# A change to a kernel

A Trainium2 kernel in raw Bass. Each change is traced through the code before it is run; then its result is given, and at the end why.

## The inputs

The reference program's inputs, by name, type and shape:

~~~text
x: float32 [32, 256, 256]
ctx_1024: float32 [32, 256, 256]
L0_attn_norm_w: float32 [256]
L0_attn_norm_b: float32 [256]
L0_attn_qkv_w: float32 [768, 256]
L0_attn_qkv_b: float32 [768]
L0_attn_proj_w: float32 [256, 256]
L0_attn_proj_b: float32 [256]
L0_xattn_ifgate_w: float32 [16, 768]
L0_xattn_ifgate_b: float32 [16]
L0_xattn_outnorm_w: float32 [256]
L0_ffn_router_w: float32 [8, 256]
L0_ffn_w1: float32 [8, 512, 256]
L0_ffn_b1: float32 [8, 512]
L0_ffn_w2: float32 [8, 256, 512]
L0_ffn_b2: float32 [8, 256]
L1_attn_time_mix_k: float32 [1, 1, 256]
L1_attn_time_mix_v: float32 [1, 1, 256]
L1_attn_time_mix_r: float32 [1, 1, 256]
L1_attn_time_decay: float32 [256]
L1_attn_time_first: float32 [256]
L1_attn_Wk: float32 [256, 256]
L1_attn_Wv: float32 [256, 256]
L1_attn_Wr: float32 [256, 256]
L1_attn_Wo: float32 [256, 256]
L1_xattn_Wq: float32 [256, 256]
L1_xattn_bq: float32 [256]
L1_xattn_Wk: float32 [256, 256]
L1_xattn_bk: float32 [256]
L1_xattn_Wv: float32 [256, 256]
L1_xattn_bv: float32 [256]
L1_xattn_Wo: float32 [256, 256]
L1_xattn_bo: float32 [256]
L1_ffn_W_in: float32 [256, 1024]
L1_ffn_b_in: float32 [1024]
L1_ffn_W_out: float32 [1024, 256]
L1_ffn_b_out: float32 [256]
~~~

## The kernel

This version passes the check below. Parts that the changes do not touch are left out, as marked.

~~~python
import concourse.bass as bass
from concourse import mybir
from contextlib import ExitStack
FP = mybir.dt.float32
BF = mybir.dt.bfloat16
ALU = mybir.AluOpType
ACT = mybir.ActivationFunctionType
AX = mybir.AxisListType
B, S, D = 32, 256, 256
P = 128
NT = B * S // P
TB = S // P
DC = D // P
PAIR = 2
TRIPS = B // PAIR
EPS = 1e-5
def batch_of(i, p):
    return i * PAIR + (p + 1)
class Chain:
    def __init__(self, eng, sem, per=0, trip=0, before=0):
        self.eng, self.sem, self.base, self.per, self.n = eng, sem, trip * per + before, per, 0
    def did(self, ins):
        self.n += 1
        ins.then_inc(self.sem, 1)
        return self
    def see(self):
        self.eng.wait_ge(self.sem, self.base + self.n)
    def end(self):
        assert self.n == self.per, (self.sem, self.n, self.per)
# ... lines 30 to 34 left out
    def sem(name):
        held.append(nc.alloc_semaphore(prefix + name))
        return held[-1]
# ... lines 38 to 42 left out
        sem = signals(nc, ctx, "ld_")
# ... lines 44 to 69 left out
        sem = signals(nc, ctx, tag)
        root, done = sem("_root"), sem("_steps")
# ... lines 72 to 84 left out
            ch.did(nc.vector.tensor_tensor(var[:], t["bn"][:, :, 2], t["bn"][:, :, 5], ALU.add)).see()
# ... lines 86 to 92 left out
def update_stats(nc, t, tile, took_wait):
    nc.vector.sem_inc(took_wait, 1)
    for c in range(TB):
        nc.vector.bn_stats(t["bn"][:, bass.ds(tile + c, 1), :].rearrange("p o s -> p (o s)"),
                           t["X"][:, bass.ds(tile + c, 1), :].rearrange("p o d -> p (o d)"))
# ... lines 98 to 100 left out
        sem = signals(nc, ctx, "a_")
        sb = lambda n, shape, dt=FP: ctx.enter_context(nc.sbuf_tensor("a_" + n, shape, dt))
        wqk, wv, wproj = sb("wqk", [P, DC, 2 * D]), sb("wv", [P, DC, D]), sb("wproj", [P, DC, D])
        bqk, bproj = sb("bqk", [P, 2 * D]), sb("bproj", [P, D])
        cols = sb("cols", [P, 3, DC])
        var2, r2 = sb("var2", [P, NT]), sb("r2", [P, NT])
        r12, gain, shift = sb("r12", [P, NT]), sb("gain", [P, NT]), sb("shift", [P, NT])
# ... lines 108 to 111 left out
        top = sb("top", [P, PAIR, DC])
# ... lines 113 to 118 left out
        w_in, root = sem("w_in"), sem("root")
        z_ready, zT_ready, hT_ready = sem("z"), sem("zT"), sem("hT")
        qk_raw, qk_ready, v_raw, v_ready = sem("qk_raw"), sem("qk"), sem("v_raw"), sem("v")
        sc_raw, ntop_ready, e_ready = sem("sc_raw"), sem("ntop"), sem("e")
        eT_raw, eT_ready, rsum_ready = sem("eT_raw"), sem("eT"), sem("rsum")
        a_raw, a_ready, o_raw, x_done = sem("a_raw"), sem("a"), sem("o_raw"), sem("x_done")
        res_scaled, res_ready, v_steps = sem("res_scaled"), sem("res"), sem("v_steps")
        took_wait = sem("took_wait")
        zB, qB, vB = (lambda p: bank[4 * p]), (lambda p: (bank[4 * p + 1], bank[4 * p + 2])), (lambda p: bank[4 * p + 3])
        ONCE, PER = 7, 2
# ... lines 129 to 146 left out
            def turned(i):
                for p in range(PAIR):
                    act.wait_ge(zT_ready, batch_of(i, p))
                    for c in range(DC):
                        nc.scalar.activation(hT[p][:, c, :], zB(p)[:, c * S:(c + 1) * S], ACT.Identity,
                                             bias=cols[:, 1, c:c + 1], scale=cols[:, 0, c:c + 1]).then_inc(hT_ready, 1)
# ... lines 153 to 178 left out
            def turn(i):
                for p in range(PAIR):
                    pe.wait_ge(z_ready, batch_of(i, p) * TB)
                    for c in range(DC):
                        for n in range(TB):
                            last = nc.tensor.transpose(zB(p)[:, c * S + n * P:c * S + (n + 1) * P],
                                                       z[p][:, n, c * P:(c + 1) * P], t["ident"][:])
                    last.then_inc(zT_ready, 1)
# ... lines 187 to 222 left out
            def project(i):
                for p in range(PAIR):
                    pe.wait_ge(a_ready, batch_of(i, p) * DC)
                    for n in range(TB):
                        for q in range(DC):
                            last = nc.tensor.matmul(vB(p)[:, n * D:(n + 1) * D], aT[p][:, q, n * P:(n + 1) * P], wproj[:, q, :],
                                                    start=q == 0, stop=q == DC - 1)
                    last.then_inc(o_raw, 1)
# ... lines 231 to 241 left out
            one.did(nc.vector.tensor_tensor(var2[:], var2[:], t["rstd"][:], ALU.mult))
            dve.wait_ge(root, 1)
            one.did(nc.vector.reciprocal(r2[:], r2[:])); one.see()
            one.did(nc.vector.tensor_tensor(r12[:], r2[:], t["rstd"][:], ALU.mult))
            one.did(nc.vector.tensor_scalar(gain[:], t["rstd"][:], 1.0, None, ALU.add))
            one.did(nc.vector.tensor_tensor(shift[:], t["mean"][:], t["rstd"][:], ALU.mult)); one.see()
# ... lines 248 to 251 left out
            def normalise(i):
                for p in range(PAIR):
                    tile = (i * PAIR + p) * TB
                    for c in range(TB):
                        nc.vector.tensor_scalar(z[p][:, c, :], t["X"][:, bass.ds(tile + c, 1), :].rearrange("p o d -> p (o d)"),
                                                t["mean"][:, bass.ds(tile + c, 1)], r12[:, bass.ds(tile + c, 1)],
                                                ALU.subtract, ALU.mult).then_inc(z_ready, 1)
# ... lines 259 to 262 left out
                        nc.vector.tensor_scalar(res[p][:, c, :], t["X"][:, bass.ds(tile + c, 1), :].rearrange("p o d -> p (o d)"),
                                                gain[:, bass.ds(tile + c, 1)], shift[:, bass.ds(tile + c, 1)],
                                                ALU.mult, ALU.add).then_inc(res_scaled, 1)
# ... lines 266 to 282 left out
            def add(i):
                for p in range(PAIR):
                    tile = (i * PAIR + p) * TB
                    dve.wait_ge(o_raw, batch_of(i, p))
                    dve.wait_ge(res_ready, batch_of(i, p))
                    nc.vector.tensor_tensor(t["X"][:, bass.ds(tile, TB), :], vB(p)[:].rearrange("p (c k) -> p c k", c=TB),
                                            res[p][:], ALU.add).then_inc(x_done, 1)
                    dve.wait_ge(x_done, batch_of(i, p) + PAIR)
                    update_stats(nc, t, tile, took_wait)
# ... lines 292 to 310 left out
        sem = signals(nc, ctx, "g_")
        sb = lambda n, shape, dt=FP: ctx.enter_context(nc.sbuf_tensor("g_" + n, shape, dt))
        LANES = range(LANES4)
# ... lines 314 to 318 left out
        w_in, gc_ready, z_ready, zT_raw, qT_ready, pre_raw, pre_ready = (sem(n) for n in ("w_in", "gc", "z", "zT", "qT", "pre_raw", "pre"))
        c_in = [sem(f"c_in{j}") for j in LANES]
        T, G = (lambda j: bank[4 + j]), bank[0]
        halves = lambda b: b[:].rearrange("p (c s) -> p c s", c=DC)
# ... lines 323 to 339 left out
                        nc.vector.tensor_scalar(z[j][:, c, :], t["X"][:, bass.ds(tile + c, 1), :].rearrange("p o d -> p (o d)"),
                                                t["mean"][:, bass.ds(tile + c, 1)], t["rstd"][:, bass.ds(tile + c, 1)],
                                                ALU.subtract, ALU.mult).then_inc(z_ready, 1)
# ... lines 343 to 377 left out
        sem = signals(nc, ctx, "m_")
        sb = lambda n, shape, dt=FP: ctx.enter_context(nc.sbuf_tensor("m_" + n, shape, dt))
        bias, rows_ = sb("bias", [P, 2]), s["rows"]
        keep, penalty = sb("keep", [P, GROUPS, S]), sb("penalty", [P, GROUPS, S])
        cum = sb("cum", [P, GROUPS, S])
        pre, g, top, m = s["pre"], s["g"], s["top"], s["m"]
        flat = lambda a: a.rearrange("p g s -> p (g s)")
        c_in, steps, tanh_done, exp_done, ln_done = (sem(n) for n in ("c_in", "steps", "tanh", "exp", "ln"))
# ... lines 386 to 420 left out
        sb = lambda n, shape, dt=FP: ctx.enter_context(nc.sbuf_tensor("b_" + n, shape, dt))
# ... lines 422 to 431 left out
        sem = signals(nc, ctx, "b_")
        sb = lambda n, shape, dt=FP: ctx.enter_context(nc.sbuf_tensor("b_" + n, shape, dt))
        LANES, JOBS, LAG, RING = range(LANES4), LANES4 * HEADS, 2, 4
# ... lines 435 to 447 left out
        decay = [sb(f"decay{k}", [P, COLS]) for k in range(RING)]
# ... lines 449 to 452 left out
        ss, den, rden, rden2, rms, scale = small
# ... lines 454 to 458 left out
        SC, DD, O, T, MT = (bank[0], bank[1]), (bank[2], bank[3]), (bank[4], bank[5]), bank[6], bank[7]
        halves = lambda b: b[:].rearrange("p (c s) -> p c s", c=DC)
        SETUP, GROUP_OPS = 4, 1 + LANES4 + HEADS
        PER = 6 * LANES4
# ... lines 463 to 491 left out
            def values(g, j):
                pool.wait_ge(c_in[j % 2], arrived(g, j))
                nc.gpsimd.sem_inc(took_pool_wait, 1)
                nc.gpsimd.tensor_copy(v[j % 2][:, :, :, 0:HD], cn[j % 2][:].rearrange("p n (h e) -> p n h e", h=HEADS)).then_inc(v_ready, 1)
# ... lines 496 to 587 left out
                                last = nc.tensor.transpose(MT[:, c * P:(c + 1) * P], gm[:, c * P:(c + 1) * P], t["ident"][:])
# ... lines 589 to 613 left out
                    nc.vector.tensor_scalar(z[j % 2][:, c, :], t["X"][:, bass.ds(tile + c, 1), :].rearrange("p o d -> p (o d)"),
                                            t["mean"][:, bass.ds(tile + c, 1)], t["rstd"][:, bass.ds(tile + c, 1)],
                                            ALU.subtract, ALU.mult).then_inc(z_ready, 1)
# ... lines 617 to 632 left out
            def add(g, j):
                tile = (g * LANES4 + j) * TB
                x = t["X"][:, bass.ds(tile, TB), :]
                dve.wait_ge(y_ready, lane_count(g, j))
                nc.vector.tensor_tensor(x, y[:].rearrange("p n h e -> p n (h e)"), x, ALU.add).then_inc(x_done, 1)
                dve.wait_ge(x_done, lane_count(g, j))
                update_stats(nc, t, tile, took_wait)
# ... lines 640 to 645 left out
                    nc.vector.tensor_scalar(right[:, h, :], col("top"), s["rows"][:, 2 + h:3 + h], s["rows"][:, 2 + HEADS + h:3 + HEADS + h],
                                            ALU.mult, ALU.add).then_inc(group, 1)
# ... lines 648 to 673 left out
EX, EF = 8, 512
EFC = EF // P
GROUP_ROWS = 2 * P
# ... lines 677 to 681 left out
def layer0_experts(nc, t, d, bank):
    ctx = ExitStack()
    with ctx:
        sb = lambda n, shape, dt=FP: ctx.enter_context(nc.sbuf_tensor("c_" + n, shape, dt))
        s = {"place": sb("place", [P, NT, CHOSEN]), "prob": sb("prob", [P, NT, CHOSEN]), "slot": sb("slot", [P, CHOSEN, NT], mybir.dt.uint32),
             "expert": sb("expert", [P, SLOT_GROUPS], mybir.dt.int32), "last": sb("last", [P, EX], mybir.dt.int32),
             "rows": nc.dram_tensor("slot_rows", (SLOT_GROUPS * GROUP_ROWS, D), FP).ap(), "y": nc.dram_tensor("slot_y", (SLOT_GROUPS * GROUP_ROWS, D), FP).ap()}
# ... lines 689 to 693 left out
def choose_experts(nc, t, d, bank, s):
    ctx = ExitStack()
    with ctx:
        sem = signals(nc, ctx, "cr_")
        sb = lambda n, shape, dt=FP: ctx.enter_context(nc.sbuf_tensor("cr_" + n, shape, dt))
        TT, WIDE = 4, 4 * P
# ... lines 700 to 705 left out
        H, L = bank[0:DC], bank[DC]
# ... lines 707 to 735 left out
            def normalise(i):
                for n in range(TT):
                    nc.vector.tensor_scalar(z[:, n, :], t["X"][:, bass.ds(i * TT + n, 1), :].rearrange("p o d -> p (o d)"),
                                            t["mean"][:, bass.ds(i * TT + n, 1)], t["rstd"][:, bass.ds(i * TT + n, 1)],
                                            ALU.subtract, ALU.mult).then_inc(z_ready, 1)
# ... lines 741 to 762 left out
def place_slots(nc, t, d, bank, s):
    ctx = ExitStack()
    with ctx:
# ... lines 766 to 770 left out
        both, scan = sb("both", [P, NT, EX]), [sb(f"scan{k}", [P, NT, EX]) for k in range(2)]
        above = sb("above", [P, EX, MAX_GROUPS])
        groups, end, base, lastf = sb("groups", [P, EX]), sb("end", [P, EX]), sb("base", [P, EX]), sb("lastf", [P, EX])
# ... lines 774 to 776 left out
        w_in, both_ready, ranked, steps, exp_ready, last_ready, zero_ready, tail_done, end_done = (
            sem(n) for n in ("w_in", "both", "ranked", "steps", "exp", "last", "zero", "tail_done", "end_done"))
        RANK, TOTAL = bank[0], bank[1]
        flat = lambda a: a[:].rearrange("p n e -> p (n e)")
# ... lines 781 to 851 left out
def fill_slots(nc, t, d, s):
    ctx = ExitStack()
    with ctx:
        sem = signals(nc, ctx, "cf_")
        sb = lambda n, shape, dt=FP: ctx.enter_context(nc.sbuf_tensor("cf_" + n, shape, dt))
        Q = 4
        z, slot = [sb(f"z{q}", [P, D]) for q in range(Q)], [sb(f"slot{q}", [P, CHOSEN], mybir.dt.uint32) for q in range(Q)]
        z_ready, took_wait, sent = sem("z"), sem("took_wait"), [sem(f"sent{q}") for q in range(Q)]
# ... lines 860 to 871 left out
        def _(dve):
            def normalise(i, q, first=False):
                n = i * Q + q
                if not first:
                    dve.wait_ge(sent[q], i * (16 * CHOSEN))
                nc.vector.tensor_copy(slot[q][:], s["slot"][:, :, bass.ds(n, 1)].rearrange("p k o -> p (k o)"))
                nc.vector.tensor_scalar(z[q][:], t["X"][:, bass.ds(n, 1), :].rearrange("p o d -> p (o d)"),
                                        t["mean"][:, bass.ds(n, 1)], t["rstd"][:, bass.ds(n, 1)],
                                        ALU.subtract, ALU.mult).then_inc(z_ready, 1)
# ... lines 881 to 885 left out
def run_experts(nc, t, d, bank, s):
    ctx = ExitStack()
    with ctx:
# ... lines 889 to 893 left out
        zT = [sb(f"zT{k}", [P, DC, GROUP_ROWS]) for k in range(2)]
# ... lines 895 to 897 left out
        zT_raw, zT_ready, h_raw, h_ready, y_raw, y_ready = (sem(n) for n in ("zT_raw", "zT", "h_raw", "h", "y_raw", "y"))
        T, H, Y = bank[0], (bank[1:3], bank[3:5]), bank[5:7]
# ... lines 900 to 925 left out
        def _(pe):
# ... lines 927 to 929 left out
            def turn(j, k, i):
                pe.wait_ge(rows_in[k], (i + 1) * 16)
                pe.wait_ge(zT_ready, j) if not isinstance(j, int) or j > 0 else None
                for c in range(DC):
                    for n in range(GROUP_TILES):
                        last = nc.tensor.transpose(T[:, (c * GROUP_TILES + n) * P:(c * GROUP_TILES + n + 1) * P], rows[k][:, n, c * P:(c + 1) * P], t["ident"][:])
                last.then_inc(zT_raw, 1)
# ... lines 937 to 945 left out
            def down(j, k, i):
                e = number(pe, j)
                pe.wait_ge(h_ready, (j + 1) * EFC)
                pe.wait_ge(y_ready, j - 1) if not isinstance(j, int) or j > 1 else None
# ... lines 950 to 974 left out
        def _(act):
            act.wait_ge(w_in, 16 * len(LOADS))
            nc.scalar.preload_act_table(ACT.Gelu)
            with act.Fori(0, HALF) as i:
                for k in range(2):
                    e = number(act, i * 2 + k)
                    for f in range(EFC):
                        if f % 2 == 0:
                            act.wait_ge(h_raw, i * 4 + (2 * k + f // 2 + 5))
                        nc.scalar.activation(h[k][:, f, :], H[k][f // 2][:, (f % 2) * GROUP_ROWS:(f % 2 + 1) * GROUP_ROWS], ACT.Gelu,
                                             bias=b1[:, bass.ds(e, 1), f:f + 1].rearrange("p o f -> p (o f)")).then_inc(h_ready, 1)
        @block.vector
        def _(dve):
            dve.wait_ge(w_in, 16 * len(LOADS))
            def turned(j, k):
                dve.wait_ge(zT_raw, j + 3)
                nc.vector.tensor_copy(zT[k][:], T[:].rearrange("p (c r) -> p c r", c=DC)).then_inc(zT_ready, 1)
            def output(j, k, i, first=False):
                e = number(dve, j)
                dve.wait_ge(y_raw, j + 1)
                if not first:
                    dve.wait_ge(y_out[k], i * 16)
                nc.vector.tensor_tensor(y[k][:], Y[k][:].rearrange("p (n d) -> p n d", n=GROUP_TILES),
                                        b2[:, bass.ds(e, 1), :].to_broadcast([P, GROUP_TILES, D]), ALU.add).then_inc(y_ready, 1)
            turned(0, 0)
            turned(1, 1)
            turned(2, 0)
            output(0, 0, 0, True)
            turned(3, 1)
            output(1, 1, 0, True)
            with dve.Fori(1, HALF - 1) as i:
                turned(i * 2 + 2, 0)
                output(i * 2, 0, i)
                turned(i * 2 + 3, 1)
                output(i * 2 + 1, 1, i)
            output(SLOT_GROUPS - 2, 0, HALF - 1)
            output(SLOT_GROUPS - 1, 1, HALF - 1)
def collect_slots(nc, t, s):
    ctx = ExitStack()
    with ctx:
        sem = signals(nc, ctx, "cc_")
        sb = lambda n, shape, dt=FP: ctx.enter_context(nc.sbuf_tensor("cc_" + n, shape, dt))
        Q = 4
        y = [[sb(f"y{q}_{k}", [P, D]) for k in range(CHOSEN)] for q in range(Q)]
        slot = [sb(f"slot{q}", [P, CHOSEN], mybir.dt.uint32) for q in range(Q)]
        added, done, slot_ready, took_wait = (sem(n) for n in ("added", "done", "slot", "took_wait"))
# ... lines 1021 to 1023 left out
        def _(pool):
            with pool.Fori(0, NT // Q) as i:
                for q in range(Q):
                    pool.wait_ge(slot_ready, i * Q + (q + 1))
                    nc.gpsimd.sem_inc(took_wait, 1)
# ... lines 1029 to 1031 left out
        def _(dve):
            def ask(i, q):
                nc.vector.tensor_copy(slot[q][:], s["slot"][:, :, bass.ds(i * Q + q, 1)].rearrange("p k o -> p (k o)")).then_inc(slot_ready, 1)
            def add(i, ask_next):
                x = lambda q: t["X"][:, bass.ds(i * Q + q, 1), :].rearrange("p o d -> p (o d)")
                weight = lambda q, k: s["prob"][:, bass.ds(i * Q + q, 1), k:k + 1].rearrange("p o k -> p (o k)")
                for q in range(Q):
                    dve.wait_ge(y_in[q], (i + 1) * (16 * CHOSEN))
                    nc.vector.scalar_tensor_tensor(x(q), y[q][0][:], weight(q, 0), x(q), ALU.mult, ALU.add).then_inc(added, 1)
                    dve.wait_ge(added, i * Q + (q + 1))
                    nc.vector.scalar_tensor_tensor(x(q), y[q][1][:], weight(q, 1), x(q), ALU.mult, ALU.add).then_inc(done, 1)
                    dve.wait_ge(done, i * Q + (q + 1))
                    if ask_next:
                        ask(i + 1, q)
                    if q % TB == TB - 1:
                        update_stats(nc, t, i * Q + q - (TB - 1), took_wait)
            for q in range(Q):
                ask(0, q)
            with dve.Fori(0, NT // Q - 1) as i:
                add(i, True)
            add(NT // Q - 1, False)
def layer1_rwkv(nc, t, d, bank):
    ctx = ExitStack()
# ... lines 1055 to 1291 stand in the diff
        sem = signals(nc, ctx, "e_")
        sb = lambda n, shape, dt=FP: ctx.enter_context(nc.sbuf_tensor("e_" + n, shape, dt))
        XH, QUADS, SLOTS, RING = 16, 4, 6, 8
        XD = D // XH
        SIDES = range(3)
        wq, wk, wv, wo = (sb("w" + m, [P, DC, D]) for m in "qkvo")
        cols = sb("cols", [P, 3, DC])
        mask = sb("mask", [P, 2])
        bo = sb("bo", [P, D])
        bq4, bkm = sb("bq4", [P, DC]), sb("bkm", [P, 2, DC])
        z, zT = sb("z", [P, TB, D]), sb("zT", [P, DC, S])
        cT = [sb(f"cT{k}", [P, DC, S]) for k in SIDES]
        qT = [sb(f"qT{k}", [P, DC, S]) for k in SIDES]
        kT = [sb(f"kT{k}", [P, 2, DC, S]) for k in SIDES]
        vx = [sb(f"vx{k}", [P, TB, XH, 32]) for k in SIDES]
        low = [sb(f"low{k}", [P, TB, S]) for k in range(RING)]
# ... lines 1308 to 1312 left out
        names = ("w_in", "setup", "z", "zT", "q", "k", "v", "neg", "ln", "low", "st", "u", "rec", "cn", "oT", "bo", "x_done", "took_wait", "took_pool_wait", "consts")
        (w_in, setup, z_ready, zT_ready, q_ready, k_ready, v_ready, neg_ready, ln_ready, low_ready, st_ready, u_ready, rec_ready,
         cn_ready, oT_ready, bo_added, x_done, took_wait, took_pool_wait, consts) = (sem(n) for n in names)
# ... lines 1316 to 1318 left out
        halves = lambda b: b[:].rearrange("p (c s) -> p c s", c=DC)
        block = ctx.enter_context(nc.Block())
        W_LOADS, SETUP, CONSTS = 7, 2 * len(SIDES), 3
        EXTRA = {0: (("start_z", 6),), 2: (("pv3_before", 7), ("start_q", 6)), 4: (("end_u0", 7), ("end_u1", 6)),
# ... lines 1323 to 1326 left out
        class Batch:
            def __init__(self, trip, side):
                self.trip, self.side, self.n = trip, side, trip * 3 + side
            def next(self):
                return Batch(self.trip, self.side + 1) if self.side < 2 else Batch(self.trip + 1, 0)
            def last(self):
                return Batch(self.trip, self.side - 1) if self.side else Batch(self.trip - 1, 2)
            def head(self, k):
                n = XH * self.side + k
                return n % SLOTS, self.trip * (3 * XH // SLOTS) + n // SLOTS
        def steps(before, after, extra):
            uses = {6: 0, 7: 0}
            for k in range(0, XH, 2):
                yield "heads", k, None, None
                for what, b in extra[k]:
                    if what.startswith("start") and not after or (what.startswith("end") or what.endswith("before")) and not before:
# ... lines 1343 to 1345 left out
        def whole(engine, body, extra=EXTRA):
# ... lines 1347 to 1362 left out
            alone(Batch(0, 0), steps(False, True, extra))
# ... lines 1364 to 1385 left out
        def _(pool):
            for k in SIDES:
                nc.gpsimd.memset(vx[k][:, :, :, XD:32], 0.0).then_inc(setup, 1)
            pool.wait_ge(setup, len(SIDES))
            for k in SIDES:
                nc.gpsimd.memset(vx[k][:, :, :, XD:XD + 1], 1.0).then_inc(setup, 1)
            pool.wait_ge(w_in, 16 * W_LOADS)
            nc.gpsimd.tensor_scalar(bq4[:], cols[:, 0, :], 0.25, None, ALU.mult).then_inc(consts, 1)
            for h in range(2):
                nc.gpsimd.tensor_scalar(bkm[:, h, :], cols[:, 1, :], mask[:, h:h + 1], None, ALU.mult).then_inc(consts, 1)
            with pool.Fori(0, B) as b:
                pool.wait_ge(z_ready, (b + 1) * TB)
# ... lines 1398 to 1401 left out
        def _(act):
# ... lines 1403 to 1406 left out
            def body(what, k, batch, slot, before):
# ... lines 1408 to 1423 left out
                if what == "start_q":
                    for c in range(DC):
                        nc.scalar.activation(qT[other][:, c, :], here[:, c * S:(c + 1) * S], ACT.Identity,
                                             bias=bq4[:, c:c + 1], scale=0.25).then_inc(q_ready, 1)
                    act.wait_ge(q_ready, (after + 1) * DC)
                    act.sem_inc(free[slot], 1)
                if what == "start_k":
                    for h in range(2):
                        for c in range(DC):
                            nc.scalar.activation(kT[other][:, h, c, :], here[:, c * S:(c + 1) * S], ACT.Identity,
                                                 bias=bkm[:, h, c:c + 1], scale=mask[:, h:h + 1]).then_inc(k_ready, 1)
# ... lines 1435 to 1524 left out
        def _(dve):
            row = lambda n: t["X"][:, bass.ds(n, 1), :].rearrange("p o d -> p (o d)")
            stat = lambda name, n: t[name][:, bass.ds(n, 1)]
            def weigh(k, batch):
                slot, _ = batch.head(k)
                n = XH * batch.n + (k + 1)
                dve.wait_ge(low_ready, n)
                if not (isinstance(batch.n, int) and batch.n == 0 and k < 8):
                    dve.wait_ge(u_ready, QUADS * batch.n + (k // 4 - 1))
                nc.vector.scalar_tensor_tensor(st[(k // 4) % 2][:, k % 4].rearrange("p n s -> p (n s)"), bank[slot][:], 0.0,
                                               low[k % RING][:].rearrange("p n s -> p (n s)"), ALU.max, ALU.add).then_inc(st_ready, 1)
# ... lines 1536 to 1593 left out
def ffn_weights(nc, t, d, bank, s):
    ctx = ExitStack()
    with ctx:
# ... lines 1597 to 1601 left out
        top, topall = sb("top", [P, 1]), sb("topall", [P, 1])
        w_in, steps, wi_ready, wT_raw, wT_ready, top_ready, all_ready = (sem(n) for n in ("w_in", "steps", "wi", "wT_raw", "wT", "top", "all"))
        block = ctx.enter_context(nc.Block())
        QUARTERS = 4
# ... lines 1606 to 1703 left out
            def turned(i, p):
                act.wait_ge(zT_raw, batch_of(i, p))
                for part in range(2):
                    nc.scalar.activation(zT[part][p][:], halves(T(p, part)), ACT.Copy).then_inc(zT_ready, 1)
# ... lines 1708 to 1726 left out
            def turn(i, p):
                pe.wait_ge(z_ready, batch_of(i, p))
                pe.wait_ge(h_ready, batch_of(i, p) * FC - (FC - 1))
                for part in range(2):
                    for c in range(DC):
                        for n in range(TB):
                            last = nc.tensor.matmul(T(p, part)[:, c * S + n * P:c * S + (n + 1) * P],
                                                    zq[part][p][:, n, c * P:(c + 1) * P], t["identb"][:], start=True, stop=True)
                last.then_inc(zT_raw, 1)
# ... lines 1736 to 1844 left out
            def add(i, p):
                x = t["X"][:, bass.ds((i * PAIR + p) * TB, TB), :]
                dve.wait_ge(o_raw, batch_of(i, p) + PAIR)
                dve.wait_ge(bo_added, batch_of(i, p))
                nc.vector.scalar_tensor_tensor(x, O(p)[:].rearrange("p (c k) -> p c k", c=TB), ish, x, ALU.mult, ALU.add).then_inc(x_done, 1)
# ... lines 1850 to 1871 left out
def build(nc, d, out):
    ctx = ExitStack()
    with ctx:
# ... lines 1875 to 1878 left out
        bank = [ctx.enter_context(nc.psum_tensor(f"bank{k}", [P, 512], FP)) for k in range(8)]
# ... lines 1880 to 1950 left out
~~~

## The check

Each version is built for the chip and then run in the instruction-level simulator with its race detector on. The run must end, and the outputs must be finite and agree with the reference within bounds. A version can fail by a data race, a semaphore race, a deadlock, NaN or inf, wrong values, a read of memory that it has not written, or a refusal by the build. The simulator fills memory that was never written with NaN and refuses most reads of bytes that still belong to an earlier tile. The race detector takes semaphore waits and drains, with what follows from them, as order. Queue order serves between TensorE's matmuls and transposes, except in the row-tile case below; on another engine it does not order a compute instruction's write after an earlier compute instruction's read, whatever the distance. It also counts as data races, when nothing orders them, two engines on one PSUM bank and 32-partition quadrant, reads included; two matmuls from different row tiles of one tiling mode into one bank and quadrant; and two Pool instructions in which different Q7 cores both read or both write the same 16 partitions, the cores being counted from each operand's start partition. A wait on an engine's compute instruction covers its earlier compute instructions. Most reads of SBUF or PSUM bytes last written under another tensor's name are refused, padding included.

## Change 1, to the kernel above

~~~diff
--- before.py
+++ after.py
@@ -1055,237 +1055,239 @@
     with ctx:
         sem = signals(nc, ctx, "d_")
         sb = lambda n, shape, dt=FP: ctx.enter_context(nc.sbuf_tensor("d_" + n, shape, dt))
-        LANES = range(PAIR)
+        TWO = range(2)
         w = [sb(f"w{m}", [P, DC, D]) for m in "kvr"]
-        wo = sb("wo", [P, DC, D])
-        cols = sb("cols", [P, 5, DC])
-        decay = sb("decay", [P, DC, S])
-        wcol = sb("wcol", [P, DC])
-        z = [sb(f"z{p}", [P, TB, D]) for p in LANES]
-        zT = [sb(f"zT{p}", [P, DC, S + 1]) for p in LANES]
-        diff = [sb(f"diff{p}", [P, DC, S]) for p in LANES]
-        mixed = [[sb(f"x{m}{p}", [P, DC, S]) for m in "kvr"] for p in LANES]
-        pp = [sb(f"pp{p}", [P, DC, S + 1]) for p in LANES]
-        aa = [sb(f"aa{p}", [P, DC, S + 1]) for p in LANES]
-        bb = [sb(f"bb{p}", [P, DC, S + 1]) for p in LANES]
-        top = [sb(f"top{p}", [P, DC, S]) for p in LANES]
-        ex = [sb(f"ex{p}", [P, 4, DC, S]) for p in LANES]
-        ev = [sb(f"ev{p}", [P, 2, DC, S]) for p in LANES]
-        num = [sb(f"num{p}", [P, DC, S]) for p in LANES]
-        den = [sb(f"den{p}", [P, DC, S]) for p in LANES]
-        rr = [sb(f"rr{p}", [P, 2, DC, S]) for p in LANES]
-        gate = [sb(f"gate{p}", [P, DC, S]) for p in LANES]
-        w_in, wexp, setup, took_wait, steps, psteps, asteps = (sem(n) for n in ("w_in", "wexp", "setup", "took_wait", "steps", "psteps", "asteps"))
-        z_ready, zT_raw, zT_ready, diff_ready, mixed_ready = (sem(n) for n in ("z", "zT_raw", "zT", "diff", "mixed"))
-        kvr_ready, decays_in, decays, firsts_in, firsts = (sem(n) for n in ("kvr", "decays_in", "decays", "firsts_in", "firsts"))
-        den_ready, num_ready, soft_ready, lnden_ready, gate_in, gate_ready = (sem(n) for n in ("den", "num", "soft", "lnden", "gate_in", "gate"))
-        pool_prev, y_ready, o_raw, x_done = (sem(n) for n in ("pool_prev", "y", "o_raw", "x_done"))
-        ev_ready, decay_set = sem("ev"), sem("decay_set")
-        K, V, R, O = ((lambda p, j=j: bank[4 * p + j]) for j in range(4))
+        now = [sb(f"now{m}", [P, DC, D]) for m in "kvr"]
+        before = [sb(f"before{m}", [P, DC, D]) for m in "kvr"]
+        wo, cols = sb("wo", [P, DC, D]), sb("cols", [P, 5, DC])
+        rest, wcol, limit, neg_limit = sb("rest", [P, 3, DC]), sb("wcol", [P, DC]), sb("limit", [P, DC]), sb("neg_limit", [P, DC])
+        shift, decay = sb("shift", [P, NT]), sb("decay", [P, DC, S])
+        z = [sb(f"z{k}", [P, TB, D]) for k in TWO]
+        zT = [sb(f"zT{k}", [P, DC, S + 1]) for k in TWO]
+        pp = [sb(f"pp{k}", [P, DC, S + 1]) for k in TWO]
+        h = [sb(f"h{k}", [P, DC, S]) for k in TWO]
+        arg = sb("arg", [P, 2, 2, DC, S])
+        ex = [sb(f"ex{k}", [P, 2, 3, DC, S]) for k in TWO]
+        state = [sb(f"state{k}", [P, 2, DC, S + 1]) for k in TWO]
+        er = [sb(f"er{k}", [P, DC, S]) for k in TWO]
+        nd, whole = sb("nd", [P, 2, DC, S]), sb("whole", [P, DC, S])
+        gate, y = sb("gate", [P, DC, S]), [sb(f"y{k}", [P, DC, S]) for k in TWO]
+        names = ("w_in", "setup", "wexp", "consts", "weights", "shift", "z", "zT_raw", "zT", "k_raw", "v_raw", "r_raw", "pp", "h", "arg", "ex", "abs", "er",
+                 "ev", "state", "prod", "nd", "whole", "ln", "gate_in", "gate", "y", "o_raw", "x_done")
+        (w_in, setup, wexp, consts, weights, shift_ready, z_ready, zT_raw, zT_ready, k_raw, v_raw, r_raw, pp_ready, h_ready, arg_ready, ex_ready, abs_ready, er_ready,
+         ev_ready, state_ready, prod_ready, nd_ready, whole_ready, ln_ready, gate_in, gate_ready, y_ready, o_raw, x_done) = (sem(n) for n in names)
+        K, V, R, T = bank[0:2], bank[2:4], bank[4:7], bank[7]
         halves = lambda b: b[:].rearrange("p (c s) -> p c s", c=DC)
+        flat = lambda a: a.rearrange("p c s -> p (c s)")
+        both = lambda a: a[:, None, :, :].to_broadcast([P, 2, DC, S])
         block = ctx.enter_context(nc.Block())
-        ONCE, PER = 1, 8 * PAIR
-        PER_POOL = 4
-        INIT = 4 * PAIR
+        INIT, CONSTS, WEIGHTS = 6, 4 + 2 * DC, 6 * DC
+        known = lambda b: 0 <= b < B
         @block.sync
         def _(sp):
             for dst, src in zip(w + [wo, cols], ("dwk", "dwv", "dwr", "dwo", "dcols")):
                 sp.dma_start(dst[:], d[src]).then_inc(w_in, 16)
         @block.gpsimd
         def _(pool):
-            for p in LANES:
-                nc.gpsimd.memset(zT[p][:, :, 0:1], 0.0).then_inc(setup, 1)
-                nc.gpsimd.memset(pp[p][:, :, 0:1], -1e30).then_inc(setup, 1)
-                nc.gpsimd.memset(aa[p][:, :, 0:1], 0.0).then_inc(setup, 1)
-                nc.gpsimd.memset(bb[p][:, :, 0:1], 0.0).then_inc(setup, 1)
-            pool.wait_ge(setup, INIT)
-            def change(i, p):
-                pool.wait_ge(zT_ready, batch_of(i, p))
-                nc.gpsimd.tensor_tensor(diff[p][:], zT[p][:, :, 1:S + 1], zT[p][:, :, 0:S], ALU.subtract).then_inc(diff_ready, 1)
-            def output(i, p):
-                ch = Chain(pool, psteps, PER_POOL, batch_of(i, p) - 1)
-                pool.wait_ge(firsts, batch_of(i, p))
-                pool.wait_ge(ev_ready, batch_of(i, p))
-                ch.did(nc.gpsimd.tensor_tensor(den[p][:], ex[p][:, 2], bb[p][:, :, 0:S], ALU.mult)).see()
-                nc.gpsimd.tensor_tensor(den[p][:], den[p][:], ex[p][:, 3], ALU.add).then_inc(den_ready, 1)
-                if not isinstance(i, int) or i > 0:
-                    pool.wait_ge(o_raw, batch_of(i - 1, p))
-                ch.did(nc.gpsimd.tensor_tensor(num[p][:], ex[p][:, 2], aa[p][:, :, 0:S], ALU.mult)).see()
-                ch.did(nc.gpsimd.tensor_tensor(num[p][:], num[p][:], ev[p][:, 1], ALU.add))
-                pool.wait_ge(lnden_ready, batch_of(i, p))
-                pool.wait_ge(gate_in, batch_of(i, p))
-                ch.did(nc.gpsimd.tensor_tensor(gate[p][:], gate[p][:], rr[p][:, 1], ALU.subtract)).see()
-                nc.gpsimd.sem_inc(pool_prev, 1)
-                ch.end()
-            def trip(i, more=True):
-                output(i, 0)
-                if more:
-                    for p in LANES:
-                        change(i + 1, p)
-                output(i, 1)
-            for p in LANES:
-                change(0, p)
-            trip(0)
-            with pool.Fori(1, TRIPS - 1) as i:
-                trip(i)
-            trip(TRIPS - 1, False)
+            for k in TWO:
+                nc.gpsimd.memset(zT[k][:, :, 0:1], 0.0).then_inc(setup, 1)
+                nc.gpsimd.memset(pp[k][:, :, 0:1], -1e30).then_inc(setup, 1)
+                nc.gpsimd.memset(state[k][:, :, :, 0:1], 0.0).then_inc(setup, 1)
         @block.scalar
         def _(act):
             nc.scalar.preload_act_table_set("natural_log_exp_and_others")
             act.wait_ge(w_in, 80)
             nc.scalar.activation(wcol[:], cols[:, 3, :], ACT.Exp).then_inc(wexp, 1)
-            def turned(i, p):
-                act.wait_ge(zT_raw, batch_of(i, p))
-                nc.scalar.activation(zT[p][:, :, 1:S + 1], halves(K(p)), ACT.Copy).then_inc(zT_ready, 1)
-            def scan_inputs(i):
-                ch = Chain(act, asteps, 2 * PAIR, i)
-                for p in LANES:
-                    act.wait_ge(kvr_ready, batch_of(i, p))
-                    ch.did(nc.scalar.activation(rr[p][:, 0], halves(R(p)), ACT.Abs)).see()
-                    ch.did(nc.scalar.activation(rr[p][:, 0], rr[p][:, 0], ACT.Exp, scale=-1.0)).see()
-                    nc.scalar.activation(rr[p][:, 0], rr[p][:, 0], ACT.Ln, bias=1.0).then_inc(soft_ready, 1)
-                for p in LANES:
-                    act.wait_ge(decays_in, batch_of(i, p))
-                    nc.scalar.activation(ex[p][:, 0:2], ex[p][:, 0:2], ACT.Exp).then_inc(decays, 1)
-                    act.wait_ge(firsts_in, batch_of(i, p))
-                    nc.scalar.activation(ex[p][:, 2:4], ex[p][:, 2:4], ACT.Exp).then_inc(firsts, 1)
-                ch.end()
-            def ln_den(i, p):
-                act.wait_ge(den_ready, batch_of(i, p))
-                nc.scalar.activation(rr[p][:, 1], den[p][:], ACT.Ln).then_inc(lnden_ready, 1)
-            def gates(i, p):
-                act.wait_ge(pool_prev, batch_of(i, p))
-                nc.scalar.activation(gate[p][:], gate[p][:], ACT.Exp).then_inc(gate_ready, 1)
-            for p in LANES:
-                turned(0, p)
-            scan_inputs(0)
-            with act.Fori(0, TRIPS - 1) as i:
-                ln_den(i, 0)
-                for p in LANES:
-                    turned(i + 1, p)
-                gates(i, 0)
-                ln_den(i, 1)
-                gates(i, 1)
-                scan_inputs(i + 1)
-            for p in LANES:
-                ln_den(TRIPS - 1, p)
-                gates(TRIPS - 1, p)
+            def normalise(b):
+                if b > 1:
+                    act.wait_ge(zT_raw, b - 1)
+                for c in range(TB):
+                    n = b * TB + c
+                    nc.scalar.activation(z[b % 2][:, c, :], t["X"][:, n, :], ACT.Identity, bias=shift[:, n:n + 1], scale=t["rstd"][:, n:n + 1]).then_inc(z_ready, 1)
+            def turned(b):
+                act.wait_ge(zT_raw, b + 1)
+                if b > 1:
+                    act.wait_ge(r_raw, b - 1)
+                nc.scalar.activation(zT[b % 2][:, :, 1:S + 1], halves(T), ACT.Copy).then_inc(zT_ready, 1)
+            def receptance(b):
+                act.wait_ge(r_raw, b + 1)
+                if b > 1:
+                    act.wait_ge(whole_ready, b - 1)
+                nc.scalar.activation(er[b % 2][:], halves(R[b % 3]), ACT.Abs).then_inc(abs_ready, 1)
+                act.wait_ge(abs_ready, b + 1)
+                nc.scalar.activation(er[b % 2][:], er[b % 2][:], ACT.Exp, scale=-1.0).then_inc(er_ready, 1)
+            def exponents(b):
+                act.wait_ge(h_ready, DC * (b + 1))
+                if b:
+                    act.wait_ge(ex_ready, b)
+                for c in range(DC):
+                    nc.scalar.activation(arg[:, 0, 0, c, :], h[b % 2][:, c, :], ACT.Relu, bias=neg_limit[:, c:c + 1]).then_inc(arg_ready, 1)
+                    nc.scalar.activation(arg[:, 0, 1, c, :], h[b % 2][:, c, :], ACT.Relu, bias=limit[:, c:c + 1], scale=-1.0).then_inc(arg_ready, 1)
+                nc.scalar.activation(arg[:, 1, 0], h[b % 2][:], ACT.Relu).then_inc(arg_ready, 1)
+                nc.scalar.activation(arg[:, 1, 1], h[b % 2][:], ACT.Relu, scale=-1.0).then_inc(arg_ready, 1)
+            def exponentials(b):
+                act.wait_ge(arg_ready, 6 * (b + 1))
+                if b > 1:
+                    act.wait_ge(nd_ready, b - 1)
+                for a in range(2):
+                    last = nc.scalar.activation(ex[b % 2][:, a, 0:3:2], arg[:, a], ACT.Exp, scale=-1.0)
+                last.then_inc(ex_ready, 1)
+            def logarithm(b):
+                act.wait_ge(whole_ready, b + 1)
+                nc.scalar.activation(whole[:], whole[:], ACT.Ln).then_inc(ln_ready, 1)
+            def gates(b):
+                act.wait_ge(gate_in, b + 1)
+                nc.scalar.activation(gate[:], gate[:], ACT.Exp).then_inc(gate_ready, 1)
+            act.wait_ge(consts, CONSTS)
+            for b in range(2):
+                normalise(b)
+            for b in range(2):
+                turned(b)
+                normalise(b + 2)
+            for b in range(B + 1):
+                if known(b):
+                    receptance(b)
+                    exponents(b)
+                if known(b - 1):
+                    logarithm(b - 1)
+                if known(b):
+                    exponentials(b)
+                if known(b + 2):
+                    turned(b + 2)
+                if known(b - 1):
+                    gates(b - 1)
+                if known(b + 4):
+                    normalise(b + 4)
         @block.tensor
         def _(pe):
-            pe.wait_ge(w_in, 80)
-            def project(i):
-                for p in LANES:
-                    pe.wait_ge(z_ready, batch_of(i, p) * TB)
+            def turn(b):
+                pe.wait_ge(z_ready, (b + 1) * TB)
+                if b:
+                    pe.wait_ge(zT_ready, b)
+                if b > 3:
+                    pe.wait_ge(x_done, b - 3)
+                for c in range(DC):
+                    for n in range(TB):
+                        last = nc.tensor.transpose(T[:, c * S + n * P:c * S + (n + 1) * P], z[b % 2][:, n, c * P:(c + 1) * P], t["ident"][:])
+                last.then_inc(zT_raw, 1)
+            def project(b, m, out, done):
+                for e in range(DC):
+                    for part in range(2):
+                        for c in range(DC):
+                            last = nc.tensor.matmul(out[:, e * S:(e + 1) * S], (before, now)[part][m][:, c, e * P:(e + 1) * P],
+                                                    zT[b % 2][:, c, part:part + S], start=part + c == 0, stop=part + c == 2)
+                last.then_inc(done, 1)
+            def keys(b):
+                pe.wait_ge(zT_ready, b + 1)
+                if b > 1:
+                    pe.wait_ge(h_ready, DC * (b - 1))
+                project(b, 0, K[b % 2], k_raw)
+            def values(b):
+                if b > 1:
+                    pe.wait_ge(ev_ready, b - 1)
+                project(b, 1, V[b % 2], v_raw)
+            def receptance(b):
+                if b > 2:
+                    pe.wait_ge(gate_in, b - 2)
+                project(b, 2, R[b % 3], r_raw)
+            def output(b):
+                pe.wait_ge(y_ready, b + 1)
+                if known(b + 3):
+                    pe.wait_ge(zT_ready, b + 4)
+                for n in range(TB):
                     for c in range(DC):
-                        for n in range(TB):
-                            last = nc.tensor.transpose(K(p)[:, c * S + n * P:c * S + (n + 1) * P],
-                                                       z[p][:, n, c * P:(c + 1) * P], t["ident"][:])
-                    last.then_inc(zT_raw, 1)
-                for p in LANES:
-                    pe.wait_ge(mixed_ready, batch_of(i, p))
-                    for m, out in enumerate((K(p), V(p), R(p))):
-                        for e in range(DC):
-                            for c in range(DC):
-                                last = nc.tensor.matmul(out[:, e * S:(e + 1) * S], w[m][:, c, e * P:(e + 1) * P], mixed[p][m][:, c, :],
-                                                        start=c == 0, stop=c == DC - 1)
-                    last.then_inc(kvr_ready, 1)
-            def output(i):
-                for p in LANES:
-                    pe.wait_ge(y_ready, batch_of(i, p))
-                    for n in range(TB):
-                        for c in range(DC):
-                            last = nc.tensor.matmul(O(p)[:, n * D:(n + 1) * D], num[p][:, c, n * P:(n + 1) * P], wo[:, c, :],
-                                                    start=c == 0, stop=c == DC - 1)
-                    last.then_inc(o_raw, 1)
-            project(0)
-            with pe.Fori(0, TRIPS - 1) as i:
-                project(i + 1)
-                output(i)
-            output(TRIPS - 1)
+                        last = nc.tensor.matmul(T[:, n * D:(n + 1) * D], y[b % 2][:, c, n * P:(n + 1) * P], wo[:, c, :], start=c == 0, stop=c == DC - 1)
+                last.then_inc(o_raw, 1)
+            pe.wait_ge(setup, INIT)
+            turn(0)
+            turn(1)
+            pe.wait_ge(weights, WEIGHTS)
+            for b in range(-1, B + 1):
+                if known(b + 1):
+                    keys(b + 1)
+                if b >= 0 and known(b + 2):
+                    turn(b + 2)
+                if known(b + 1):
+                    values(b + 1)
+                    receptance(b + 1)
+                if known(b - 1):
+                    output(b - 1)
         @block.vector
         def _(dve):
+            def maxima(b):
+                dve.wait_ge(k_raw, b + 1)
+                if b > 1:
+                    dve.wait_ge(arg_ready, 6 * (b - 1))
+                nc.vector.tensor_tensor_scan(pp[b % 2][:, :, 1:S + 1], decay[:], halves(K[b % 2]), -1e30, ALU.add, ALU.max).then_inc(pp_ready, 1)
+                dve.wait_ge(pp_ready, b + 1)
+                for c in range(DC):
+                    nc.vector.scalar_tensor_tensor(h[b % 2][:, c, :], K[b % 2][:, c * S:(c + 1) * S], cols[:, 4, c:c + 1], pp[b % 2][:, c, 0:S],
+                                                   ALU.add, ALU.subtract).then_inc(h_ready, 1)
+            def states(b):
+                dve.wait_ge(ex_ready, b + 1)
+                dve.wait_ge(v_raw, b + 1)
+                nc.vector.tensor_tensor(ex[b % 2][:, :, 1], ex[b % 2][:, :, 2], both(halves(V[b % 2])), ALU.mult).then_inc(ev_ready, 1)
+                dve.wait_ge(ev_ready, b + 1)
+                nc.vector.tensor_tensor_scan(state[b % 2][:, :, :, 1:S + 1], both(ex[b % 2][:, 0, 0]), ex[b % 2][:, 0, 1:3], 0.0, ALU.mult, ALU.add).then_inc(state_ready, 1)
+            def ratio(b):
+                dve.wait_ge(state_ready, b + 1)
+                nc.vector.tensor_tensor(nd[:], state[b % 2][:, :, :, 0:S], both(ex[b % 2][:, 1, 0]), ALU.mult).then_inc(prod_ready, 1)
+                dve.wait_ge(prod_ready, b + 1)
+                nc.vector.tensor_tensor(nd[:], nd[:], ex[b % 2][:, 1, 1:3], ALU.add).then_inc(nd_ready, 1)
+                dve.wait_ge(nd_ready, b + 1)
+                dve.wait_ge(er_ready, b + 1)
+                nc.vector.scalar_tensor_tensor(flat(whole[:]), flat(er[b % 2][:]), 1.0, flat(nd[:, 1]), ALU.add, ALU.mult).then_inc(whole_ready, 1)
+            def gates(b):
+                dve.wait_ge(ln_ready, b + 1)
+                nc.vector.scalar_tensor_tensor(flat(gate[:]), R[b % 3][:], 0.0, flat(whole[:]), ALU.min, ALU.subtract).then_inc(gate_in, 1)
+            def weigh(b):
+                dve.wait_ge(gate_ready, b + 1)
+                if b > 1:
+                    dve.wait_ge(o_raw, b - 1)
+                nc.vector.tensor_tensor(y[b % 2][:], nd[:, 0], gate[:], ALU.mult).then_inc(y_ready, 1)
+            def add(b):
+                x = t["X"][:, b * TB:(b + 1) * TB, :]
+                dve.wait_ge(o_raw, b + 1)
+                nc.vector.tensor_tensor(x, T[:].rearrange("p (c k) -> p c k", c=TB), x, ALU.add).then_inc(x_done, 1)
+                dve.wait_ge(x_done, b + 1)
+                for n in range(b * TB, (b + 1) * TB):
+                    nc.vector.bn_stats(t["bn"][:, n, :], t["X"][:, n, :])
+            ch = Chain(dve, consts, CONSTS)
+            ch.did(nc.vector.tensor_tensor(shift[:], t["mean"][:], t["rstd"][:], ALU.mult)).see()
+            ch.did(nc.vector.tensor_scalar(shift[:], shift[:], -1.0, None, ALU.mult))
+            dve.wait_ge(w_in, 80)
             dve.wait_ge(wexp, 1)
-            nc.vector.memset(decay[:], -1.0).then_inc(steps, 1)
-            dve.wait_ge(steps, 1)
+            nc.vector.memset(decay[:], -1.0)
+            ch.did(nc.vector.tensor_tensor(limit[:], cols[:, 4, :], wcol[:], ALU.subtract)).see()
+            ch.did(nc.vector.tensor_scalar(neg_limit[:], limit[:], -1.0, None, ALU.mult))
             for c in range(DC):
-                nc.vector.tensor_scalar(decay[:, c, :], decay[:, c, :], wcol[:, c:c + 1], None, ALU.mult).then_inc(decay_set, 1)
-            dve.wait_ge(decay_set, DC)
+                ch.did(nc.vector.tensor_scalar(decay[:, c, :], decay[:, c, :], wcol[:, c:c + 1], None, ALU.mult))
+            ch.see()
+            for c in range(DC):
+                ch.did(nc.vector.memset(decay[:, c, 0:1], -1e30))
+            nc.vector.tensor_scalar(rest[:], cols[:, 0:3, :], -1.0, 1.0, ALU.mult, ALU.add)
+            for m in range(3):
+                for c in range(DC):
+                    nc.vector.tensor_scalar(now[m][:, c, :], w[m][:, c, :], cols[:, m, c:c + 1], None, ALU.mult).then_inc(weights, 1)
+            ch.see()
+            ch.end()
+            for m in range(3):
+                for c in range(DC):
+                    nc.vector.tensor_scalar(before[m][:, c, :], w[m][:, c, :], rest[:, m, c:c + 1], None, ALU.mult).then_inc(weights, 1)
             dve.wait_ge(setup, INIT)
-            dve.wait_ge(w_in, 80)
-            def normalise(i):
-                for p in LANES:
-                    tile = (i * PAIR + p) * TB
-                    for c in range(TB):
-                        nc.vector.tensor_scalar(z[p][:, c, :], t["X"][:, bass.ds(tile + c, 1), :].rearrange("p o d -> p (o d)"),
-                                                t["mean"][:, bass.ds(tile + c, 1)], t["rstd"][:, bass.ds(tile + c, 1)],
-                                                ALU.subtract, ALU.mult).then_inc(z_ready, 1)
-            def mix(i):
-                for p in LANES:
-                    dve.wait_ge(diff_ready, batch_of(i, p))
-                    for m in range(3):
-                        for c in range(DC):
-                            last = nc.vector.scalar_tensor_tensor(mixed[p][m][:, c, :], diff[p][:, c, :], cols[:, m, c:c + 1],
-                                                                  zT[p][:, c, 0:S], ALU.mult, ALU.add)
-                    last.then_inc(mixed_ready, 1)
-            def scan(i):
-                ch = Chain(dve, steps, PER, i, ONCE)
-                for p in LANES:
-                    k, v, r = halves(K(p)), halves(V(p)), halves(R(p))
-                    dve.wait_ge(kvr_ready, batch_of(i, p))
-                    for c in range(DC):
-                        ch.did(nc.vector.tensor_tensor_scan(pp[p][:, c, 1:S + 1], decay[:, c, :], k[:, c, :], -1e30, ALU.add, ALU.max))
-                    ch.see()
-                    for c in range(DC):
-                        ch.did(nc.vector.scalar_tensor_tensor(top[p][:, c, :], k[:, c, :], cols[:, 4, c:c + 1], pp[p][:, c, 0:S], ALU.add, ALU.max))
-                    ch.did(nc.vector.tensor_tensor(ex[p][:, 0], pp[p][:, :, 0:S], decay[:], ALU.add)).see()
-                    nc.vector.tensor_tensor(ex[p][:, 1], k, pp[p][:, :, 1:S + 1], ALU.subtract)
-                    nc.vector.tensor_tensor(ex[p][:, 0], ex[p][:, 0], pp[p][:, :, 1:S + 1], ALU.subtract).then_inc(decays_in, 1)
-                    nc.vector.tensor_tensor(ex[p][:, 2], pp[p][:, :, 0:S], top[p][:], ALU.subtract)
-                    for c in range(DC):
-                        last = nc.vector.scalar_tensor_tensor(ex[p][:, 3, c, :], k[:, c, :], cols[:, 4, c:c + 1], top[p][:, c, :], ALU.add, ALU.subtract)
-                    last.then_inc(firsts_in, 1)
-                    dve.wait_ge(soft_ready, batch_of(i, p))
-                    nc.vector.scalar_tensor_tensor(gate[p][:], r, 0.0, rr[p][:, 0], ALU.min, ALU.subtract).then_inc(gate_in, 1)
-                for p in LANES:
-                    v = halves(V(p))
-                    dve.wait_ge(decays, batch_of(i, p))
-                    ch.did(nc.vector.tensor_tensor(ev[p][:, 0], ex[p][:, 1], v, ALU.mult))
-                    for c in range(DC):
-                        last = nc.vector.tensor_tensor_scan(bb[p][:, c, 1:S + 1], ex[p][:, 0, c, :], ex[p][:, 1, c, :], 0.0, ALU.mult, ALU.add)
-                    ch.see()
-                    for c in range(DC):
-                        ch.did(nc.vector.tensor_tensor_scan(aa[p][:, c, 1:S + 1], ex[p][:, 0, c, :], ev[p][:, 0, c, :], 0.0, ALU.mult, ALU.add))
-                    dve.wait_ge(firsts, batch_of(i, p))
-                    nc.vector.tensor_tensor(ev[p][:, 1], ex[p][:, 3], v, ALU.mult).then_inc(ev_ready, 1)
-                ch.end()
-            def weigh(i):
-                for p in LANES:
-                    dve.wait_ge(gate_ready, batch_of(i, p))
-                    nc.vector.tensor_tensor(num[p][:], num[p][:], gate[p][:], ALU.mult).then_inc(y_ready, 1)
-            def add(i):
-                for p in LANES:
-                    tile = (i * PAIR + p) * TB
-                    x = t["X"][:, bass.ds(tile, TB), :]
-                    dve.wait_ge(o_raw, batch_of(i, p))
-                    nc.vector.tensor_tensor(x, O(p)[:].rearrange("p (c k) -> p c k", c=TB), x, ALU.add).then_inc(x_done, 1)
-                    dve.wait_ge(x_done, batch_of(i, p))
-                    update_stats(nc, t, tile, took_wait)
-            normalise(0)
-            mix(0)
-            scan(0)
-            normalise(1)
-            with dve.Fori(0, TRIPS - 2) as i:
-                mix(i + 1)
-                weigh(i)
-                scan(i + 1)
-                normalise(i + 2)
-                add(i)
-            mix(TRIPS - 1)
-            weigh(TRIPS - 2)
-            scan(TRIPS - 1)
-            add(TRIPS - 2)
-            weigh(TRIPS - 1)
-            add(TRIPS - 1)
+            for b in range(B + 2):
+                if known(b):
+                    maxima(b)
+                if known(b - 1):
+                    ratio(b - 1)
+                if known(b - 2):
+                    add(b - 2)
+                if known(b - 1):
+                    gates(b - 1)
+                if known(b):
+                    states(b)
+                if known(b - 1):
+                    weigh(b - 1)
 def layer1_stablemax(nc, t, d, bank):
     ctx = ExitStack()
     with ctx:
~~~

### Trace

1. The diff in its own order, within the layer 1 function.
- Tensors: `LANES` becomes `TWO`; `mixed`, `diff`, `aa`, `bb`, `top`, `ev`, `num`, `den`, `rr` go. `now`, `before`, `rest`, `limit`, `neg_limit`, `shift`, `h`, `arg`, `state`, `er`, `nd`, `whole`, `y` come.
- Semaphores: 29 names. Banks: K = 0-1, V = 2-3, R = 4-6, T = 7.
- Sync: same five loads into `w_in`.
- Pool: only six memsets on column 0 of `zT`, `pp`, `state`.
- Scalar: normalise, turned, receptance, exponents, exponentials, logarithm, gates, all unrolled over 32 batches.
- Tensor: turn, keys, values, receptance, output.
- Vector: constants and weights, then maxima, ratio, add, gates, states, weigh.

2. Space. One [P, 2, 256] fp32 is 2 KiB. `w`, `now`, `before` take 18, `wo` 2, `decay` 2, `z` 4, `zT` 4, `pp` 4, `h` 4, `arg` 8, `ex` 24, `state` 8, `er` 4, `nd` 4, `whole` 2, `gate` 2, `y` 4: about 94 KiB. The removed set is also about 94 KiB. No growth.

3. Names against semaphores: 18 in the first line group and 11 in the second, on both sides of the unpacking. 29 = 29. Chain count: two on `shift`, `limit`, `neg_limit`, two decay products, two memsets = 8 = `4 + 2 * DC`; `ch.end()` holds. Weights: 6 `now` + 6 `before` = 12 = `6 * DC`.

4. Arithmetic. Does one flattened scan leak from c = 0 to c = 1? For `pp`, decay column 0 is -1e30, so the running value falls away and K wins. For `state`, `h` at column 0 is about 1e30, `Relu` keeps it, and Exp with scale -1 gives 0, so the carry is multiplied by zero. The leak does not occur. At s = 0 the denominator is 0·0 + exp(-0) = 1, so Ln is finite. `before` on `zT[..., 0:S]` plus `now` on `1:S+1` equals the removed mix. Start is true only at part + c == 0, stop only at 2, the fourth matmul being (1,1). Numbers agree.

5. Bank T. turn(4) follows output(0), and `pe.wait_ge(x_done, b - 3)` = 1 is add(0). output(0) waits `zT_ready` 4, so turned(3) has read. At the tail, output(29) has no turn before it: is add(28) done? y_ready 30 comes from weigh(29) in Vector trip 30, and add(28) precedes it there; a wait covers earlier instructions. output(31) likewise through weigh(31), after add(30). Closed.

6. K, V, R. keys(b) waits `h_ready` 2(b-1), the last reader of K two batches back. values(b) waits `ev_ready`. receptance(b) waits `gate_in` b-2, and gates(b-3) itself waited `ln_ready`, issued after Abs on the same Scalar engine. No pair of engines meets in a bank.

7. Deadlock, middle trip b = 5. PE trip 6: keys(7) needs turned(7), Scalar trip 5; turn(8) needs add(4), Vector trip 6, which needs output(4), PE trip 5. Then weigh(5) needs Scalar gates(5) in trip 6, after turned(8), which needs turn(8), already issued before output(5). No cycle. The tail trips only drop work.

8. Scalar buffers. `arg` is rewritten after `ex_ready` b; `ex[b % 2]` after `nd_ready` b-1, whose instruction follows the scan that reads `ex`; `er` after `whole_ready` b-1; `zT` after `r_raw` b-1; `z` after `zT_raw` b-1. These hold.

9. Vector constants. `memset(decay)` carries no increment, but the `.see()` at count 3 on `limit` is later, so it is covered. Next come the two memsets of column 0, counts 7 and 8. Then `nc.vector.tensor_scalar(rest[:], ...)` with no increment. Then six `now` products raise `weights`, and `ch.see()` waits `consts` ≥ 8. Does this cover `rest`? Count 8 belongs to the second memset, issued before `rest`. No Vector wait on `weights` exists. So `before[m]` reads `rest[:, m, c:c + 1]` as scalar operand with no semaphore wait behind its writer. The Trainium skill's VectorE page states that the drain between operations does not make a same-engine read after write safe, though one intervening operation removed the stale read on silicon. Six stand between here, but they are not a wait or a drain. The detector accepts waits and drains as order, so this pair appears unordered.

10. Same-engine reuse of `nd` on Vector. weigh(b-1) reads `nd[:, 0]`; ratio(b) in the next trip rewrites `nd`. In a middle trip, say trip 6, maxima(6) stands between weigh(4) of trip 5 and ratio(5). It issues the scan and waits `pp_ready` 7; that scan follows weigh(4), so the wait covers it. The same wait covers every trip up to 31.

11. The last trips by hand. Trip 31: maxima(31), ratio(30), add(29), gates(30), states(31), weigh(30). Trip 32: `known(32)` is false, so no maxima; ratio(31) begins at once. Its wait is `state_ready` ≥ 32, raised by the scan of states(31), which was issued before weigh(30). Then `nc.vector.tensor_tensor(nd[:], ...)` writes `nd`. Is weigh(30)'s read covered? weigh(30) raises only `y_ready`, which Vector never waits on, and PE's output(30) leads back to Vector only through `o_raw` 31 in add(30), after ratio(31). No Scalar signal taken before the write follows weigh(30): `er_ready` comes later, and the `gate_ready` 31 wait precedes weigh(30). The write after the earlier read is unordered, and queue order on Vector does not serve.

12. Neighbours in the same tail. `whole` is rewritten after gates(30), whose read is covered through `gate_in` and the `gate_ready` 31 wait. `gate` is rewritten by gates(31) after add(30) waited `o_raw` 31, which depends on weigh(30); safe. `y` waits `o_raw` b-1. Only `nd` is open.

13. Weighing. The values, spaces and cycles come out sound. Two orderings do not: `rest` into `before`, met in setup, where a wait stops one instruction short, and `nd` between weigh(30) and ratio(31), which no line orders on any schedule. The second stands firmly even if distance helped the first. The forecast is a report by the race detector.

Verdict before the run: it fails with a data race (chance of passing: 5 in 100).

### Result

The version was refused by the build.

~~~text
AssertionError: tensor_tensor_scan requires [partition, free] operands; got out=(128, 2, 256), data0=(128, 2, 256), data1=(128, 2, 256)
  line 1886, in build: layer(nc, t, d, bank)
  line 1215, in layer1_rwkv: @block.vector
  line 1280, in _: maxima(b)
  line 1221, in maxima: nc.vector.tensor_tensor_scan(pp[b % 2][:, :, 1:S + 1], decay[:], halves(K[b % 2]), -1e30, ALU.add, ALU.max).then_inc(pp_ready, 1)
~~~

## Trying a fix

The build refuses the first Vector scan, in `maxima`: `out`, `data0` and `data1` are each (128, 2, 256), while `tensor_tensor_scan` takes a partition axis and one free axis. The change set this off by replacing scans per `c` with one over both halves. Step 4 weighed only the carried value, not the rank. The slice `1:S + 1` leaves a gap between the halves of `pp`, so flattening cannot serve. The scan in `states` has the same slip with (128, 2, 2, 256). The repair tried here uses 1 scan per half in `maxima` and 4 in `states`, with only the last raising the semaphore, so every count stands. Two orderings behind the refusal are mended too: steps 9 and 11 name `rest` before `before`, and `nd` between `weigh(30)` and `ratio(31)`.

~~~diff
--- before.py
+++ after.py
@@ -1219,5 +1219,7 @@
                 if b > 1:
                     dve.wait_ge(arg_ready, 6 * (b - 1))
-                nc.vector.tensor_tensor_scan(pp[b % 2][:, :, 1:S + 1], decay[:], halves(K[b % 2]), -1e30, ALU.add, ALU.max).then_inc(pp_ready, 1)
+                for c in range(DC):
+                    last = nc.vector.tensor_tensor_scan(pp[b % 2][:, c, 1:S + 1], decay[:, c, :], K[b % 2][:, c * S:(c + 1) * S], -1e30, ALU.add, ALU.max)
+                last.then_inc(pp_ready, 1)
                 dve.wait_ge(pp_ready, b + 1)
                 for c in range(DC):
@@ -1229,7 +1231,12 @@
                 nc.vector.tensor_tensor(ex[b % 2][:, :, 1], ex[b % 2][:, :, 2], both(halves(V[b % 2])), ALU.mult).then_inc(ev_ready, 1)
                 dve.wait_ge(ev_ready, b + 1)
-                nc.vector.tensor_tensor_scan(state[b % 2][:, :, :, 1:S + 1], both(ex[b % 2][:, 0, 0]), ex[b % 2][:, 0, 1:3], 0.0, ALU.mult, ALU.add).then_inc(state_ready, 1)
+                for a in range(2):
+                    for c in range(DC):
+                        last = nc.vector.tensor_tensor_scan(state[b % 2][:, a, c, 1:S + 1], ex[b % 2][:, 0, 0, c, :], ex[b % 2][:, 0, a + 1, c, :], 0.0, ALU.mult, ALU.add)
+                last.then_inc(state_ready, 1)
             def ratio(b):
                 dve.wait_ge(state_ready, b + 1)
+                if b:
+                    dve.wait_ge(y_ready, b)
                 nc.vector.tensor_tensor(nd[:], state[b % 2][:, :, :, 0:S], both(ex[b % 2][:, 1, 0]), ALU.mult).then_inc(prod_ready, 1)
                 dve.wait_ge(prod_ready, b + 1)
@@ -1264,7 +1271,7 @@
                 ch.did(nc.vector.tensor_scalar(decay[:, c, :], decay[:, c, :], wcol[:, c:c + 1], None, ALU.mult))
             ch.see()
+            nc.vector.tensor_scalar(rest[:], cols[:, 0:3, :], -1.0, 1.0, ALU.mult, ALU.add)
             for c in range(DC):
                 ch.did(nc.vector.memset(decay[:, c, 0:1], -1e30))
-            nc.vector.tensor_scalar(rest[:], cols[:, 0:3, :], -1.0, 1.0, ALU.mult, ALU.add)
             for m in range(3):
                 for c in range(DC):
~~~

Every scan operand is now (128, 256), each half starts from its own initial value, and `pp_ready` and `state_ready` still rise once per batch. The wait on `y_ready` counts `weigh(b - 1)`, already issued, so it cannot deadlock; `rest` now precedes counts 7 and 8 of `consts`. No tensor or semaphore is added. The main risk is a later refusal of the four-axis operands made by `both`, or an ordering that only the run shows. Chance of passing: 77 in 100.

The patched version passed the check.

The run confirms that per-half scans build and agree with the reference; the patched version was not run on a chip. It cures the refusal but gives up the merged scans: six per batch replace two. The `rest` and `y_ready` hunks were not run alone, so neither is proven necessary. With scans per half, the `decay` column memsets are no longer needed for the carry, but counts 7 and 8 of `consts`, which now cover `rest`, still come from them.

## Why change 1 failed

The deciding rule comes from the build: a `tensor_tensor_scan` operand has one partition axis and one free axis. Before the change, loops over `c` protected these lines: the `pp`, `bb` and `aa` scans all took `[P, S]` slices such as `decay[:, c, :]`. `maxima(0)` is the first scan that the Vector block emits, so the build stopped there, before any order between instructions was judged.

On a chip. The build refuses this version, so no program exists and nothing reaches a chip.

The trace in hindsight. Step 4 went wrong. It asked "Does one flattened scan leak from c = 0 to c = 1?" and so took for granted that a scan accepts several free dimensions. Its arithmetic on the carry is right but presupposes a legal call. No step checked the new operands' rank. The removed code showed the warning: its scans sat in `for c in range(DC)`, and the change dropped both the loop and the slice. That alone does not prove the rule, but it marks an operand form that the printed old scans did not use.

Steps 9 and 11 name further pairs with no wait between them. Both follow from the printed waits: `consts` 8 did not cover `rest`, and nothing covered weigh(30) before ratio(31). The refused build never reached them, and no run kept either pair with legal scans, so no report confirms them. The patched version leaves neither open: `rest` comes before the last two counted memsets, and `ratio` gains `dve.wait_ge(y_ready, b)`, which is 31 for ratio(31). Step 13 forecast a report by the race detector, though a build check comes before any race.

To carry over. When a change adds a `tensor_tensor_scan` call or alters its operands, as in merging a loop of them into one, write out the shape of each operand and require `[partition, free]` before judging carries or order.
